# A change to a kernel

A Trainium2 kernel in raw Bass. Each change is traced through the code before it is run; then its result is given, and at the end why.

## The inputs

From the reference program:

~~~python
kernel_name = 'mk_cond_seq_d1_seqx_r2_a3c5b6'
~~~

The reference program's inputs, by name, type and shape:

~~~text
x: float32 [2, 2048, 576]
cond_1152: float32 [2, 576]
L0_cond_w_mod: float32 [576, 3456]
L0_cond_b_mod: float32 [3456]
L0_cond_w_qkv: float32 [576, 1728]
L0_cond_b_qkv: float32 [1728]
L0_cond_g_q: float32 [36]
L0_cond_g_k: float32 [36]
L0_cond_w_proj: float32 [576, 576]
L0_cond_b_proj: float32 [576]
L0_cond_w1: float32 [576, 2304]
L0_cond_b1: float32 [2304]
L0_cond_w2: float32 [2304, 576]
L0_cond_b2: float32 [576]
~~~

## The kernel

This version passes the check below. Parts that the changes do not touch are left out, as marked.

~~~python
import concourse.bass as bass
import numpy as np
from concourse import mybir
from collections import namedtuple
from contextlib import ExitStack
F32 = mybir.dt.float32
F16 = mybir.dt.float16
F32R = mybir.dt.float32r
BF16 = mybir.dt.bfloat16
I32 = mybir.dt.int32
ALU = mybir.AluOpType
ACT = mybir.ActivationFunctionType
AX = mybir.AxisListType
B, N, H = 2, 2048, 576
# ... lines 15 to 18 left out
P = 128
KF = H // P
KT = H - KF * P
KC = KF + 1
# ... lines 23 to 25 left out
NT = N // P
GH = 4
NG = NH // GH
# ... lines 29 to 33 left out
SP = 112
FT = MLP // P
PAIRS = FT // 2
# ... lines 37 to 43 left out
STEPS = NT // 2
UNITS = GH * NCH
LAG = 3
# ... lines 47 to 51 left out
LOW_AT = LAG + 1
# ... lines 53 to 60 left out
class Start:
# ... lines 62 to 64 left out
    def __init__(self, nc, ctx, keep, place, ps, wq, xhi, x, c, w_mod, b_mod, w_qkv, b_qkv, g_q, g_k, b2, gates_dram, mlp_rows):
        sb = lambda n, s, d, at: place("st_" + n, s, d, at)
        sem = lambda n: ctx.enter_context(nc.semaphore("st_" + n))
# ... lines 68 to 259 left out
    def slice_at(self, G, u, late=0):
        return (G, u - 1 - late) if G in (0, 1) and isinstance(u, int) and 1 <= u - late <= self.SLICED else None
# ... lines 262 to 274 left out
    def high_word(self, act, n, i):
# ... lines 276 to 279 left out
        elif i == KF:
# ... lines 281 to 287 left out
    def low_word(self, dve, n, i):
# ... lines 289 to 292 left out
        elif i == KF:
# ... lines 294 to 307 left out
def attention_mlp(nc, keep, place, x, c, w_mod, b_mod, w_qkv, b_qkv, g_q, g_k, b2, sums_dram, den_dram, rden_dram, mods_dram, mlp_rows, out, halves,
                  w_proj, b_proj, w1, b1, w2, gates_dram):
    with ExitStack() as ctx:
        sem = lambda n: ctx.enter_context(nc.semaphore("at_" + n))
        xf = x.rearrange("b n h -> (b n) h")
        GROUPS = B * NG
        TILES = (GROUPS - 1) * NT
# ... lines 315 to 356 left out
        ps = ctx.enter_context(nc.psum_tensor("at_ps", [P, 8, 512], F32))
# ... lines 358 to 370 left out
        scores_ready, exp_done, pv_done = sem("scores"), sem("exp"), sem("pv")
# ... lines 372 to 374 left out
        t_mm, t_sq, t_ssq, t_msq, t_rstd, t_yn, t_yg, t_high, t_low, t_stored = (
            sem("t_" + n) for n in ("mm", "sq", "ssq", "msq", "rstd", "yn", "yg", "high", "low", "stored"))
# ... lines 377 to 379 left out
        w_loaded, w_high, w_low, w_stored = sem("w_loaded"), sem("w_high"), sem("w_low"), sem("w_stored")
        SLICED = NG
        SLICES = Mlp.SLICES
# ... lines 383 to 392 left out
        SPLIT_UNITS = (GROUPS - 1) * UNITS
        splits_before = lambda U: min(U, SPLIT_UNITS) * SPLITS
        ends = Ends(t_mm, t_yn, t_stored, scores_ready, pv_done, exp_done, oT_ready, oT_stored, low_p_used, splits_before(GROUPS * UNITS))
        start = Start(nc, ctx, keep, place, ps, wq, xhi, x, c, w_mod, b_mod, w_qkv, b_qkv, g_q, g_k, b2, gates_dram, mlp_rows)
        rest = Mlp(nc, ctx, keep, place, ps, ends, x, sums_dram, den_dram, rden_dram, out, halves, b1, w2, gates_dram, mlp_rows)
# ... lines 398 to 416 left out
        def _(sp):
# ... lines 418 to 449 left out
            for stored, tiles in zip(tq_stored, STORED):
                sp.wait_ge(stored, 16 * tiles)
# ... lines 452 to 467 left out
            def store_slice(i):
                src, _, places = slices[i]
                for to, part in zip(places, word_of(i)[1:]):
                    sp.dma_start(to, part[0:src.shape[0]]).then_inc(w_stored, 16)
            def unit(G, u):
                U = G * UNITS + u
                if G == STATS_IN and u >= UNITS // 2:
                    load_row(2 * u - UNITS)
                r = hat_lowered(G, u)
                if G in HAT_GROUPS and u == 0:
                    sp.wait_ge(scores_ready, G * UNITS * STEPS)
                    both = start.later[G % 2][:, 2:6, HOLE // 2:HOLE // 2 + HALF]
                    sp.dma_start(both, bcast(mods_dram.rearrange("v (a n) -> (v a) n", a=2), 0, P)).then_inc(n_rows, 16)
                    load_hat(hat_in(G, 1)[1])
                if G == HATS_IN and u == LATE_FROM:
                    sp.wait_ge(scores_ready, (G * UNITS + UNITS // 2) * STEPS)
                    for i, row in enumerate((scale_row[1], shift_row[1])):
                        sp.dma_start(row, bcast(mods_dram.rearrange("v (a n) -> (v a) n", a=2)[2 * i:2 * i + 2], 0, P)).then_inc(n_rows, 16)
                i = U - SLICED * UNITS
                if 0 <= i <= SLICES:
                    if i == 0:
                        sp.wait_ge(n_lo, NT + 1)
                    else:
                        sp.wait_ge(w_low, i)
                        store_slice(i - 1)
                    if i < SLICES:
                        src = slices[i][0]
                        sp.dma_start(xy[0:src.shape[0], 0:src.shape[1]], src).then_inc(w_loaded, 16)
                if G == 1 and u == 0:
                    sp.wait_ge(scores_ready, UNITS * STEPS)
                    sp.wait_ge(start.w_loaded, 16 * 8)
                    start.load_words(sp, 1)
                if G < GROUPS - 1:
                    sp.wait_ge(t_low, U + 2)
                    sp.wait_ge(t_high, 2 * U + 3)
                    if G in HAT_GROUPS and u == HOLE // P:
                        sp.wait_ge(n_turned, 32 * (HAT_FIRST[1] if G == HATS_IN else NT) + 32)
                    sp.dma_start_transpose(qkT[(G + 1) % 2][:, :, bass.ds(u * P, P)],
                                           tstk[:, :, :].rearrange("p e n -> p (e n)")).then_inc(t_stored, 16)
                if U == 0:
# ... lines 508 to 513 stand in the diff
                    load_row(2 * u - UNITS + 1)
                if G == GROUPS - 2 and u == rest.DEN_IN:
# ... lines 516 to 525 stand in the diff
                        load_hat(r + 1)
                    for part, whole in ((hat_hi, xhi), (hat_lo, xlo)):
                        sp.dma_start_transpose(whole[:, :, r * P:(r + 1) * P], part[hat_in(G, u)[2]]).then_inc(n_turned, 16)
            for G in range(GROUPS):
                for u in range(UNITS):
                    unit(G, u)
            store_sums(GROUPS - 1, UNITS - 1)
            sp.wait_ge(oT_stored, OS * (GROUPS * UNITS + OT))
            rest.sync(sp)
        @block.gpsimd
        def _(pool):
            def head(Hh):
                part, h, a = (Hh // GH) % 2, Hh % GH, Hh % 2
                if Hh == 0:
                    pool.wait_ge(raw_ready, RAWS)
                    pool.wait_ge(v_blank, 1)
                else:
                    pool.wait_ge(exp_done, (Hh * NCH - 1) * STEPS + 3)
                if Hh >= 2:
                    pool.wait_ge(low_p_used, (Hh - 1) * NCH * SPLITS)
                rows = v32[:, part * NT + 2 * SPLIT[0]:part * NT + 2 * SPLIT[-1] + 2, h, :]
                pool.tensor_copy(vr[:, a, :, 0:RW], rows).then_inc(v_high, 1)
                pool.tensor_copy(v16[:, a, :, :], rows)
                pool.wait_ge(v_high, Hh + 1)
                pool.tensor_tensor(vr[:, a, :, HP:HP + HD], rows[:, :, 0:HD], vr[:, a, :, 0:HD].bitcast(F32), ALU.subtract).then_inc(head_ready, 1)
            def tile_power(X):
                if X in EPS_BY_POOL:
                    pool.wait_ge(t_ssq, X + 1)
                    pool.tensor_tensor(tssq[:, 1, :], tssq[:, 0, :], keep.head_eps[:, 0:QK], ALU.add).then_inc(t_msq, 1)
                pool.wait_ge(t_msq, X + 1)
                pool.tensor_tensor(tssq[:, 1, :], tssq[:, 1, :], keep.power[:, 0:QK], ALU.pow).then_inc(t_rstd, 1)
            def rstd_of(t):
                pool.wait_ge(mv_ready, t + 1)
                pool.tensor_tensor(rstd[:, 0, :], mv[:, :, 1], keep.eps[:, 0:TPC], ALU.add).then_inc(var_ready, 1)
# ... lines 560 to 604 left out
            for U in range(GROUPS * UNITS):
# ... lines 606 to 623 left out
                if G == GROUPS - 1:
                    rest.gpsimd_early(pool, u)
            rest.gpsimd(pool)
        @block.scalar
        def _(act):
# ... lines 629 to 639 left out
            def keep_sums(U):
                act.wait_ge(low_p_used, splits_before(U))
                act.wait_ge(pv_done, U * STEPS + 1)
# ... lines 643 to 653 left out
            def word_high(i):
                act.wait_ge(w_loaded, 16 * i + 16)
                act.wait_ge(w_stored, 32 * i + 32)
                word, high, _ = word_of(i)
                act.activation(high, word, ACT.Copy, scale=WS).then_inc(w_high, 1)
            def unit(G, u):
# ... lines 660 to 663 left out
                tail, fresh = G < GROUPS - 1, G < GROUPS - 2 or (G == GROUPS - 2 and not at_end)
                row = (G % 2) * NT if at_end else ((G + 1) % 2) * NT + u + 1
                for s in range(STEPS):
                    n = U * STEPS + s
                    act.wait_ge(scores_ready, n + 1)
                    V, t = divmod(n - NP, STEPS)
                    if is_split(V, t):
                        act.wait_ge(low_p_ready, split_number(V, t) + 1)
                    elif V >= 0:
                        act.wait_ge(pv_done, n + 1 - NP + 1)
                    elif n == 0:
# ... lines 675 to 677 left out
                    if s == 0 and 0 < U - SLICED * UNITS <= SLICES:
# ... lines 679 to 696 left out
                    if G == GROUPS - 1:
                        rest.scalar_early(act, u, s)
# ... lines 699 to 794 left out
            for G in range(GROUPS):
                for u in range(UNITS):
                    unit(G, u)
            keep_sums(GROUPS * UNITS)
            rest.scalar(act)
        @block.vector
        def _(dve):
# ... lines 802 to 823 left out
            def round_p(U, s):
                n = split_number(U, s)
                dve.wait_ge(exp_done, U * STEPS + s + 3)
                if n >= NZ:
                    V, k = divmod(n - NZ, SPLITS)
                    dve.wait_ge(pv_done, V * STEPS + SPLIT[k] + 2)
# ... lines 830 to 858 left out
            def unit(G, u):
# ... lines 860 to 863 left out
                tail, fresh = G < GROUPS - 1, G < GROUPS - 2 or (G == GROUPS - 2 and not at_end)
                for s in range(STEPS):
                    n = U * STEPS + s
# ... lines 867 to 869 left out
                    if s == 2 and 0 < U - SLICED * UNITS <= SLICES:
# ... lines 871 to 905 left out
                    if G == GROUPS - 2 and isinstance(u, int) and u == rest.INVERT_IN and s == 2:
                        rest.invert_den(dve, 0)
                    if G == GROUPS - 1:
                        rest.vector_early(dve, u, s)
                        rest.vector_blocks(dve, u, s)
# ... lines 911 to 919 left out
            nc.vector.memset(keep.gate[:, 22:23], 0.0).then_inc(w_stored, 32)
            rest.credits()
# ... lines 922 to 1041 left out
            for G in range(GROUPS):
# ... lines 1043 to 1056 left out
            rest.vector(dve)
        @block.tensor
        def _(pe):
            def scores(G, U, h, qc, s):
                pe.wait_ge(exp_done, U * STEPS + s + 1)
# ... lines 1062 to 1068 left out
                last.then_inc(scores_ready, 1)
            def on_whole(U, s):
                V, t = divmod(U * STEPS + s - LAG, STEPS)
# ... lines 1072 to 1074 left out
            def sums(U, s):
                G, h = U // UNITS, U % UNITS // NCH
                pe.wait_ge(exp_done, U * STEPS + s + 3)
                for a in range(2):
                    last = nc.tensor.matmul(acc[a * HP:a * HP + RW, bank_of(U)], v32[:, (G % 2) * NT + 2 * s + a, h, :], p[:, s % NP, a * CH:(a + 1) * CH],
                                            start=(s == 0), stop=(s == STEPS - 1), skip_group_check=True)
# ... lines 1081 to 1090 left out
            def sums_low(U, s):
                Hh, k, n = U // NCH, SPLIT.index(s), split_number(U, s)
                pe.wait_ge(low_p_ready, n + 1)
                for a in range(2):
                    last = nc.tensor.matmul(acc[a * HP:a * HP + RW, bank_of(U)], v16[:, Hh % 2, 2 * k + a, :], rest_of_p[:, n % NL, a * CH:(a + 1) * CH],
                                            start=False, stop=(s == STEPS - 1), skip_group_check=True)
# ... lines 1097 to 1184 left out
            def attend(G, u):
                h, qc, U = u // NCH, u % NCH, G * UNITS + u
                at_end = u == UNITS - 1
                fresh = G < GROUPS - 2 or (G == GROUPS - 2 and not at_end)
                for s in range(STEPS):
# ... lines 1190 to 1200 left out
                    if s == LOW_AT and 0 < U <= SPLIT_UNITS:
                        for t in SPLIT:
                            sums_low(U - 1, t)
                    V, t = divmod(U * STEPS + s - LAG, STEPS)
                    if is_split(V, t):
                        sums_high(V, t)
                    elif V >= 0:
# ... lines 1208 to 1210 left out
                    if G == GROUPS - 1:
                        rest.tensor_early(pe, u, s)
            for G in range(GROUPS):
                with pe.If(pe_unsafe > 0):
                    with pe.Fori(0, GH * NT) as n:
                        g, h, i = G * GH * NT + n, n // NT, n % NT
                        if G == 0:
                            pe.wait_ge(raw_ready, RAWS)
                            for stored, tiles in zip(tq_stored, STORED):
                                pe.wait_ge(stored, 16 * tiles)
# ... lines 1221 to 1223 left out
                        pe.wait_ge(exp_done, G * UNITS * STEPS + 2)
# ... lines 1225 to 1233 left out
                    pe.nop()
                for u in range(UNITS):
                    attend(G, u)
            for s in range(STEPS - LAG, STEPS):
                sums(GROUPS * UNITS - 1, s)
            rest.tensor(pe)
def head_rows(k):
    f, end = k * P, min((k + 1) * P, H)
    while f < end:
        h, d = f // HD, f % HD
        heads = (end - f) // HD if d == 0 else 0
        width = heads * HD if heads else min(HD - d, end - f)
        yield f - k * P, f - k * P + width, h, max(heads, 1)
        f += width
def w1_places(w1, k, f, n):
    odd, at = divmod(f, FT // 2)
    of = lambda p0, p1, slot: w1[p0:p1, at:at + n, odd, slot, :]
    if k < KF:
        return of(0, P, k), of(0, P, KF + k)
    return tuple(of(side * KT, (side + 1) * KT, 2 * KF) for side in (odd, 1 - odd))
Halves = namedtuple("Halves", "wp w1 w2")
Ends = namedtuple("Ends", "t_mm t_yn t_stored scores_ready pv_done exp_done oT_ready oT_stored low_p_used all_splits")
class Mlp:
    UNITS_DONE = B * NG * UNITS
    TILES = (B * NG - 1) * NT
    CHUNKS = B * NCH
    DW = NH * N // P
    SLICES = KC + 1 + KC * 4
    DEN_IN, INVERT_IN = 12, 14
    MULTIPLY_IN, LOW_IN = ({u: k for k, u in enumerate(at)} for at in ((1, 3, 4, 5, 7), (2, 4, 5, 6, 8)))
    SUMS_AT = {2: 2, 4: 3, 5: 4}
    HIGH_IN = MULTIPLY_IN
    PROJECT_IN = {9 + i: i for i in range(TPC)}
# ... lines 1267 to 1272 stand in the diff
        sb = lambda n, s, d, at: place("ml_" + n, s, d, at)
        sem = lambda n: ctx.enter_context(nc.semaphore("ml_" + n))
        self.nc, self.keep, self.ps, self.ends = nc, keep, ps, ends
        self.xf = x.rearrange("b n h -> (b n) h")
        self.outf = out.rearrange("b n h -> (b n) h")
        self.sums_dram, self.den_dram, self.rden_dram, self.gates_dram, self.mlp_rows = sums_dram, den_dram, rden_dram, gates_dram, mlp_rows
        self.halves, self.b1, self.w2 = halves, b1, w2
        self.wp = sb("wp", [P, 10, H], F16, 0)
        self.ring = sb("ring", [P, RING, BLOCK], F16, 11520)
        self.ohi = sb("ohi", [P, KC, CH], F16, 52992)
        self.olo = sb("olo", [P, KC, CH], F16, 58112)
        held = sb("held", [P, 2 * 3 * CH], F32, 63232)
        self.hat = sb("hat", [P, TPC, 2, KC * P], F16, 63232)
        self.slot = held[:, :].rearrange("p (s v n) -> p s v n", s=2, v=3)
        self.xhi = sb("xhi", [P, KC, CH], F16, 75520)
        self.xlo = sb("xlo", [P, KC, CH], F16, 80640)
        self.shifted = sb("shifted", [P, 2, KC * P], F32, 85760)
        self.gates = sb("gates", [P, 3, H], F32, 90880)
        self.mod = sb("mod", [P, 2, H], F32, 97792)
        self.part = sb("part", [P, 2, H], F32, 103680)
        self.x1 = sb("x1", [P, 2 * TPC, H], F32, 108288)
        self.hid = sb("hid", [P, 7, PAIRS, 2, CH // 2], F16, 126720)
        self.g32 = sb("g32", [P, 2, 2 * CH], F32, 191232)
        self.mix = sb("mix", [P, 5, CH // 2], F32, 199424)
        self.corner = sb("corner", [P, 2, HALF], F32, 204544)
        self.den = [sb(f"den{b}", [P, 2 * self.DW], F32, 207104) for b in range(B)]
        self.w2_in = sb("w2_in", [P, 2, 4, HALF], F32, 75520)
        self.w2_mix = sb("w2_mix", [P, 5, HALF], F32, 176384)
        self.w2_parts = sb("w2_parts", [P, 2, 2, 7, HALF], F16, 182144)
        self.stats = sb("stats", [P, TPC, 2, 6], F32, 209152)
        self.mv = sb("mv", [P, TPC, 2], F32, 209344)
        self.rstd = sb("rstd", [P, 2, TPC], F32, 209376)
        self.b1col = sb("b1col", [P, FT], F32, 209408)
        self.held_loaded, self.x_loaded, self.stored = [sem("held_loaded0"), sem("held_loaded1")], sem("x_loaded"), sem("stored")
        self.den_loaded, self.rden_ready, self.rden_stored = sem("den_loaded"), sem("rden"), sem("rden_stored")
        self.added, self.den_added = sem("added"), sem("den_added")
        self.o_ready, self.ohi_ready, self.olo_ready = sem("o"), sem("ohi"), sem("olo")
        self.pair_ready, self.pair_taken, self.x1_ready = sem("pair"), sem("pair_taken"), sem("x1r")
        self.stats_ready, self.mv_ready, self.var_ready, self.rstd_ready, self.x1b_ready = (
            sem("stats"), sem("mv"), sem("var"), sem("rstd"), sem("x1b"))
        self.hat_step, self.hat_hi, self.hat_lo, self.turned = sem("hat_step"), sem("hat_hi"), sem("hat_lo"), sem("turned")
        self.up_ready, self.gelu_done, self.mixed, self.hhi_ready, self.hlo_ready, self.out_ready = (
            sem("up"), sem("gelu"), sem("mixed"), sem("hhi"), sem("hlo"), sem("outr"))
        self.m_done, self.m_copied, self.down_step = sem("m_done"), sem("m_copied"), sem("down_step")
        self.ring_loaded = [sem(f"ring_loaded{n}") for n in range(RING)]
        self.w2_in_loaded, self.w2_step, self.w2_stored = (sem("w2_" + n) for n in ("in_loaded", "step", "stored"))
        self.gates_loaded, self.b1_loaded = sem("gates_loaded"), sem("b1_loaded")
        self.blank, self.wp_loaded = sem("blank"), sem("wp_loaded")
        self.first_stats, self.first_mv, self.first_var, self.first_rstd = sem("first_stats"), sem("first_mv"), sem("first_var"), sem("first_rstd")
        sides = lambda k: (0,) if k < KF else (0, KT)
        loads = [len(sides(k)) * (2 + len(list(head_rows(k)))) for k in range(KC)]
        self.sides = sides
        self.per_chunk = [sum(loads[a::2]) for a in range(2)]
        self.so_far = [sum(loads[k % 2:k + 1:2]) for k in range(KC)]
    def total(self, k):
        return self.slot[:, k % 2, 0, :]
    def den_half(self, t, b):
        return t[b * NCH:(b + 1) * NCH, :, :].rearrange("c h t -> (c h t)").rearrange("(p n) -> p n", p=P)
    def quarters(self, n):
        return self.g32[:, n % 2, :].rearrange("p (a t) -> p a t", a=4)
    def m_banks(self, idx):
        at = (0, 2, 4, 0, 2, 4, 2)[idx]
        return self.ps[:, at:at + 2, 0:HALF]
    def up_bank(self, f):
        return self.ps[:, (0, 1, 6, 7)[f % 4], :]
    def pair(self, r):
        return self.ps[:, 2 + 2 * (r % 2):4 + 2 * (r % 2), 0:HALF]
    @property
    def early_pair(self):
        return self.ps[:, 6:8, 0:HALF]
    def credits(self):
        for n, (s_, credit) in enumerate(((self.stored, 16), (self.gelu_done, 2))):
            self.nc.vector.memset(self.keep.gate[:, 24 + n:25 + n], 0.0).then_inc(s_, credit)
    def load_sums(self, sp, J, ks):
        for k in ks:
            rows = P if k < KF else KT
            loaded = self.held_loaded[k % 2]
            if k >= 2:
                sp.wait_ge(self.olo_ready, J * KC + k - 1)
            for side in self.sides(k):
                for part in range(2):
                    sp.dma_start(self.slot[side:side + rows, k % 2, part, :],
                                 self.sums_dram[part, J:J + 1, k * P:k * P + rows, :].rearrange("c d t -> (c d) t")).then_inc(loaded, 16)
# ... lines 1356 to 1358 left out
    def load_x(self, sp, J):
        sp.wait_ge(self.stored, 16 * J if J else 16)
# ... lines 1361 to 1366 left out
    def turn_row(self, sp, n):
        i = n % TPC
        sp.wait_ge(self.hat_lo, n + 1)
        for half, part in enumerate((self.xhi, self.xlo)):
            sp.dma_start_transpose(part[:, :, i * P:(i + 1) * P], self.hat[:, i, half, :]).then_inc(self.turned, 16)
    def load_wp(self, sp):
        wp, rows = self.wp, lambda half, r0, r1: self.halves.wp[half, r0:r1, :]
        for half in range(2):
            sp.dma_start(wp[:, half * KF:(half + 1) * KF, :], rows(half, 0, KF * P).rearrange("(k p) n -> p k n", p=P)).then_inc(self.wp_loaded, 16)
            sp.dma_start(wp[half * KT:(half + 1) * KT, 8, :], rows(half, KF * P, H)).then_inc(self.wp_loaded, 16)
        sp.wait_ge(self.blank, 1)
        sp.dma_start(wp[0:KT, 9, :], rows(0, KF * P, H)).then_inc(self.wp_loaded, 16)
        for half, row in ((0, 64), (1, 96)):
            sp.dma_start(wp[row:row + 1, 9, :], rows(half, H, H + 1)).then_inc(self.wp_loaded, 16)
    def load_block(self, sp, J, b):
        n = J * BLOCKS + b
        slot = n % RING
        if b >= RING:
            self.block_used(sp, J, b - RING)
        elif J:
            self.block_used(sp, J - 1, b + BLOCKS - RING)
        if b < W1_BLOCKS:
            width = min(FT - 4 * b, 4) * (2 * KF + 1) * P
            src = self.halves.w1.rearrange("p f a s n -> p (f a s n)")[:, b * 4 * (2 * KF + 1) * P:b * 4 * (2 * KF + 1) * P + width]
        else:
            width, src = BLOCK, self.halves.w2[B_OF[b - W1_BLOCKS]].rearrange("p j h n -> p (j h n)")
        sp.dma_start(self.ring[:, slot, 0:width], src).then_inc(self.ring_loaded[slot], 16)
    def block_used(self, sp, J, b):
        if b < W1_BLOCKS:
            sp.wait_ge(self.up_ready, J * FT + min(4 * b + 4, FT))
        else:
            sp.wait_ge(self.m_done, J * 7 + b - W1_BLOCKS + 1)
    def block(self, pe, J, b):
# ... lines 1400 to 1414 stand in the diff
            for half in range(2):
                sp.dma_start(self.halves.w2[:, :, j, half, :].rearrange("m p n -> p m n"), self.w2_parts[:, j % 2, half, :, :]).then_inc(self.w2_stored, 16)
    def vector_blocks(self, dve, u, s):
        if not 1 <= u <= PAIRS:
            return
        nc, j = self.nc, u - 1
        w, mix = self.w2_in[:, j % 2, :, :], self.w2_mix
        hi, lo = self.w2_parts[:, j % 2, 0, :, :], self.w2_parts[:, j % 2, 1, :, :]
        if s == 0:
            dve.wait_ge(self.w2_in_loaded, 32 * j + 32)
            if j == 0:
                dve.wait_ge(self.ends.low_p_used, self.ends.all_splits)
            else:
                dve.wait_ge(self.w2_step, 4 * j)
            nc.vector.tensor_tensor(mix[:, 0:2, :], w[:, 0:2, :], w[:, 2:4, :], ALU.subtract)
            nc.vector.tensor_tensor(mix[:, 2:4, :], bcast(w[:, 0, :], 1, 2), w[:, 1:4:2, :], ALU.add)
            nc.vector.tensor_tensor(mix[:, 4, :], w[:, 2, :], w[:, 3, :], ALU.add).then_inc(self.w2_step, 1)
        if s == 2:
            if j >= 2:
                dve.wait_ge(self.w2_stored, 32 * j - 32)
            dve.wait_ge(self.w2_step, 4 * j + 1)
            nc.vector.tensor_scalar(hi[:, 0:5, :], mix[:, :, :], WS, None, ALU.mult)
            nc.vector.tensor_scalar(hi[:, 5:7, :], w[:, 0:4:3, :], WS, None, ALU.mult).then_inc(self.w2_step, 1)
        if s == 4:
            dve.wait_ge(self.w2_step, 4 * j + 2)
            nc.vector.scalar_tensor_tensor(out=lo[:, 0:5, :], in0=mix[:, :, :], scalar=WS, in1=hi[:, 0:5, :], op0=ALU.mult, op1=ALU.subtract).then_inc(self.w2_step, 1)
        if s == 6:
            nc.vector.scalar_tensor_tensor(out=lo[:, 5:7, :], in0=w[:, 0:4:3, :], scalar=WS, in1=hi[:, 5:7, :], op0=ALU.mult, op1=ALU.subtract).then_inc(self.w2_step, 1)
    def load_den(self, sp, b):
        for part in range(2):
            sp.dma_start(self.den[b][:, part * self.DW:(part + 1) * self.DW], self.den_half(self.den_dram[part], b)).then_inc(self.den_loaded, 16)
    def store_rden(self, sp, b):
        sp.wait_ge(self.rden_ready, b + 1)
        sp.dma_start(self.den_half(self.rden_dram, b), self.den[b][:, self.DW:2 * self.DW]).then_inc(self.rden_stored, 16)
    def sync_early(self, sp, u):
        ends = self.ends
        if u == 0:
            sp.wait_ge(ends.t_mm, self.TILES)
            sp.wait_ge(ends.t_stored, 16 * self.TILES + 16)
            sp.wait_ge(ends.scores_ready, (self.UNITS_DONE - UNITS) * STEPS)
            sp.wait_ge(self.rden_stored, 16)
            self.load_sums(sp, 0, (0, 1))
            self.load_wp(sp)
        if u == 1:
            sp.wait_ge(ends.pv_done, (self.UNITS_DONE - UNITS) * STEPS + 1)
            self.load_x(sp, 0)
        if u == 8:
            self.load_gates(sp, 0, 0, 3)
            self.load_mod(sp, 0)
        if u == 9:
            with self.nc.allow_non_contiguous_dma(reason="a short vector"):
                for odd in range(2):
                    sp.dma_start(self.b1col.rearrange("p (f a) -> p f a", a=2)[:, :, odd],
                                 self.b1[odd * PAIRS * P:(odd + 1) * PAIRS * P].rearrange("(f p) -> p f", p=P)).then_inc(self.b1_loaded, 16)
        if u in self.SUMS_AT:
            self.load_sums(sp, 0, (self.SUMS_AT[u],))
        if u in self.BLOCK_IN:
            self.load_block(sp, 0, self.BLOCK_IN[u])
        if u - 1 in self.NORMAL_IN:
            self.turn_row(sp, self.NORMAL_IN[u - 1])
    def sync(self, sp):
        quarter = lambda J, a, h: (self.outf[J * CH + a * CH // 2:J * CH + (a + 1) * CH // 2, h * HALF:(h + 1) * HALF].rearrange("(i p) n -> p i n", p=P),
                                   self.x1[:, (J % 2) * TPC + 2 * a:(J % 2) * TPC + 2 * a + 2, h * HALF:(h + 1) * HALF])
        def store(J):
            sp.wait_ge(self.out_ready, 4 * (J + 1))
            sp.dma_start(self.outf[J * CH:(J + 1) * CH, :].rearrange("(i p) n -> p i n", p=P),
                         self.x1[:, (J % 2) * TPC:(J % 2 + 1) * TPC, :]).then_inc(self.stored, 16)
        sp.wait_ge(self.ends.pv_done, self.UNITS_DONE * STEPS + 1)
        sp.wait_ge(self.w2_stored, 32 * PAIRS)
# ... lines 1484 to 1486 left out
        for J in range(self.CHUNKS):
            more = J + 1 < self.CHUNKS
            if J:
                store(J - 1)
            if more:
# ... lines 1492 to 1494 left out
            if more:
# ... lines 1496 to 1509 left out
            for b in range(6, BLOCKS):
                self.load_block(sp, J, b)
                if more and b in self.TURN_BEHIND:
                    for i in self.TURN_BEHIND[b]:
                        self.turn_row(sp, (J + 1) * TPC + i)
            if more:
# ... lines 1516 to 1522 left out
        for n, (a, h) in enumerate(((1, 0), (0, 1), (1, 1), (0, 0))):
            sp.wait_ge(self.out_ready, 4 * last + n + 1)
            sp.dma_start(*quarter(last, a, h)).then_inc(self.stored, 16)
        sp.wait_ge(self.stored, 16 * (self.CHUNKS + 4))
# ... lines 1527 to 1533 left out
    def gpsimd(self, pool):
        pool.wait_ge(self.gates_loaded, 32)
        for J in range(self.CHUNKS):
# ... lines 1537 to 1541 left out
            if J == 0:
                pool.wait_ge(self.ends.pv_done, self.UNITS_DONE * STEPS + 1)
# ... lines 1544 to 1550 left out
    def high_o(self, act, J, k):
        act.wait_ge(self.o_ready, J * KC + k + 1)
        act.copy(self.ohi[:, k, :], self.total(k)).then_inc(self.ohi_ready, 1)
    def hat_high(self, act, n):
        act.wait_ge(self.hat_step, 3 * n + 3)
        act.copy(self.hat[:, n % TPC, 0, :], self.shifted[:, n % 2, :]).then_inc(self.hat_hi, 1)
    def scalar_early(self, act, u, s):
        if u in self.HIGH_IN and s == 7:
            self.high_o(act, 0, self.HIGH_IN[u])
        if u in self.NORMAL_IN and s == 7:
            self.hat_high(act, self.NORMAL_IN[u])
    def scalar(self, act):
        def gelu(J, f):
            m, n = J * FT + f, J * PAIRS + f // 2
            act.wait_ge(self.up_ready, m + 1)
            if n >= 2 and f % 2 == 0:
                act.wait_ge(self.hlo_ready, 3 * n - 3)
            act.activation(self.g32[:, n % 2, (f % 2) * CH:(f % 2 + 1) * CH], self.up_bank(f), ACT.Gelu_apprx_tanh, bias=self.b1col[:, f:f + 1],
                           scale=1.0 / WS).then_inc(self.gelu_done, 1)
        def high(J, j):
            n = J * PAIRS + j
            act.wait_ge(self.gelu_done, 2 * n + 2 + 2)
            act.copy(self.hid[:, 5:7, j, 0, :], self.quarters(n)[:, 0:4:3, :]).then_inc(self.hhi_ready, 1)
            act.wait_ge(self.mixed, 3 * n + 1)
            act.copy(self.hid[:, 0:2, j, 0, :], self.mix[:, 0:2, :]).then_inc(self.hhi_ready, 1)
            act.wait_ge(self.mixed, 3 * n + 3)
            act.copy(self.hid[:, 2:5, j, 0, :], self.mix[:, 2:5, :]).then_inc(self.hhi_ready, 1)
        def take(J, idx, out, rows, quarters):
            if rows:
                act.wait_ge(self.x1_ready, rows)
            if quarters:
                act.wait_ge(self.out_ready, quarters)
            act.wait_ge(self.m_done, 7 * J + idx + 1)
            act.copy(out, self.m_banks(idx)).then_inc(self.m_copied, 1)
        act.wait_ge(self.b1_loaded, 32)
        act.wait_ge(self.w2_stored, 32 * PAIRS)
# ... lines 1587 to 1600 stand in the diff
            take(J, 0, self.part[:, 1, :].rearrange("p (i n) -> p i n", i=2), TPC * (J + 2) if more else TPC * (J + 1), 4 * J)
            take(J, 1, self.corner[:, :, :], 0, 4 * J)
            take(J, 3, self.corner[:, :, :], 0, 4 * J + 1)
    def add_o(self, dve, J, k):
        dve.wait_ge(self.held_loaded[k % 2], 16 * (self.per_chunk[k % 2] * J + self.so_far[k]))
        self.nc.vector.tensor_tensor(self.total(k), self.total(k), self.slot[:, k % 2, 1, :], ALU.add).then_inc(self.added, 1)
    def multiply_o(self, dve, J, k):
        dve.wait_ge(self.added, J * KC + k + 1)
        self.nc.vector.tensor_tensor(self.total(k), self.total(k), self.slot[:, k % 2, 2, :], ALU.mult).then_inc(self.o_ready, 1)
    def low_o(self, dve, J, k):
        rows = P if k < KF else KT
        dve.wait_ge(self.ohi_ready, J * KC + k + 1)
        self.nc.vector.tensor_tensor(self.olo[0:rows, k, :], self.total(k)[0:rows, :], self.ohi[0:rows, k, :], ALU.subtract).then_inc(self.olo_ready, 1)
    def invert_den(self, dve, b):
        dve.wait_ge(self.den_loaded, 16 * 2 * (b + 1))
        self.nc.vector.tensor_tensor(self.den[b][:, 0:self.DW], self.den[b][:, 0:self.DW], self.den[b][:, self.DW:2 * self.DW], ALU.add).then_inc(self.den_added, 1)
        dve.wait_ge(self.den_added, b + 1)
        self.nc.vector.reciprocal(self.den[b][:, self.DW:2 * self.DW], self.den[b][:, 0:self.DW]).then_inc(self.rden_ready, 1)
    def vector_early(self, dve, u, s):
        if u == 0 and s == 2:
            dve.wait_ge(self.ends.t_mm, self.TILES)
            self.nc.vector.memset(self.wp[64:P, 9, :], 0.0).then_inc(self.blank, 1)
            self.nc.vector.memset(self.olo[64:P, KF, :], 1.0)
        if u in self.MULTIPLY_IN and s == 3:
            self.add_o(dve, 0, self.MULTIPLY_IN[u])
        if u in self.MULTIPLY_IN and s == 5:
            self.multiply_o(dve, 0, self.MULTIPLY_IN[u])
        if u in self.LOW_IN and s == 1:
            self.low_o(dve, 0, self.LOW_IN[u])
        if u == 9 and s == 1:
            dve.wait_ge(self.gates_loaded, 32)
            dve.wait_ge(self.x_loaded, 16)
        if u in self.PROJECT_IN and s == 7:
# ... lines 1634 to 1675 left out
    def vector(self, dve):
# ... lines 1677 to 1704 left out
        def hidden(J, j):
            n = J * PAIRS + j
            q, mix, hid = self.quarters(n), self.mix, self.hid
            dve.wait_ge(self.gelu_done, 2 * n + 2 + 2)
            if n:
                dve.wait_ge(self.hlo_ready, 3 * n)
            nc.vector.tensor_tensor(mix[:, 0:2, :], q[:, 0:2, :], bcast(q[:, 3, :], 1, 2), ALU.add).then_inc(self.mixed, 1)
            nc.vector.tensor_tensor(mix[:, 2:4, :], q[:, 1:3, :], q[:, 0:4:3, :], ALU.subtract).then_inc(self.mixed, 1)
            nc.vector.tensor_tensor(mix[:, 4, :], q[:, 0, :], q[:, 2, :], ALU.add).then_inc(self.mixed, 1)
            dve.wait_ge(self.hhi_ready, 3 * n + 1)
            nc.vector.tensor_tensor(hid[:, 5:7, j, 1, :], q[:, 0:4:3, :], hid[:, 5:7, j, 0, :], ALU.subtract).then_inc(self.hlo_ready, 1)
            dve.wait_ge(self.hhi_ready, 3 * n + 2)
            nc.vector.tensor_tensor(hid[:, 0:2, j, 1, :], mix[:, 0:2, :], hid[:, 0:2, j, 0, :], ALU.subtract).then_inc(self.hlo_ready, 1)
            dve.wait_ge(self.hhi_ready, 3 * n + 3)
            nc.vector.tensor_tensor(hid[:, 2:5, j, 1, :], mix[:, 2:5, :], hid[:, 2:5, j, 0, :], ALU.subtract).then_inc(self.hlo_ready, 1)
        def down(J):
            u, v = (self.part[:, n, :].rearrange("p (i n) -> p i n", i=2) for n in range(2))
            c, M = self.corner[:, :, :], self.m_banks
            step, done = 12 * J, 7 * J
            def fold(out, a, b, op):
                nc.vector.tensor_tensor(out, a, b, op).then_inc(self.down_step, 1)
            def finish(of, n, a, h):
                cols = slice(h * HALF, (h + 1) * HALF)
                rows = self.x1[:, (J % 2) * TPC + 2 * a:(J % 2) * TPC + 2 * a + 2, cols]
                dve.wait_ge(self.down_step, step + n - 1)
                fold(of, of, bcast(self.gates[:, 1, cols], 1, 2), ALU.mult)
                dve.wait_ge(self.down_step, step + n)
                nc.vector.tensor_tensor(rows, rows, of, ALU.add).then_inc(self.out_ready, 1)
            dve.wait_ge(self.m_done, done + 2)
            dve.wait_ge(self.m_copied, 3 * J + 2)
            fold(u, v, M(1), ALU.subtract)
            dve.wait_ge(self.m_done, done + 3)
            fold(v, v, M(2), ALU.subtract)
            fold(c, c, M(2), ALU.subtract)
            dve.wait_ge(self.x1b_ready, J + 1)
            if J == NCH:
                dve.wait_ge(self.gates_loaded, 96)
            finish(c, 4, 1, 0)
            dve.wait_ge(self.m_done, done + 4)
            dve.wait_ge(self.m_copied, 3 * J + 3)
            dve.wait_ge(self.down_step, step + 1)
            fold(u, u, M(3), ALU.add)
            dve.wait_ge(self.m_done, done + 5)
            fold(v, v, M(4), ALU.subtract)
            fold(c, c, M(4), ALU.add)
            finish(c, 8, 0, 1)
            dve.wait_ge(self.m_done, done + 6)
            fold(u, u, M(5), ALU.add)
            finish(u, 10, 1, 1)
            dve.wait_ge(self.m_done, done + 7)
            fold(v, v, M(6), ALU.add)
            finish(v, 12, 0, 0)
# ... lines 1757 to 1780 stand in the diff
    def tensor_early(self, pe, u, s):
        if u in self.PROJECT_IN and self.PROJECT_AT[s]:
            i, (n0, n1) = self.PROJECT_IN[u], self.PROJECT_AT[s]
            ops = list(split_products(self.ohi, self.olo, self.wp, slice(i * P, (i + 1) * P), slice(0, H)))
            if n0 == 0:
                if i == 0:
                    pe.wait_ge(self.olo_ready, KC)
                    pe.wait_ge(self.wp_loaded, 16 * 7)
                    pe.wait_ge(self.ends.t_yn, self.TILES + 1)
                else:
                    pe.wait_ge(self.pair_taken, i)
            for n in range(n0, n1):
                l, w = ops[n]
                for half in range(2):
                    last = self.nc.tensor.matmul(self.early_pair[:, half, :], l, w[:, half * HALF:(half + 1) * HALF],
                                                 start=(n == 0), stop=(n == len(ops) - 1))
            if n1 == len(ops):
                last.then_inc(self.pair_ready, 1)
    def tensor(self, pe):
        nc, keep, ends = self.nc, self.keep, self.ends
        def by_token(i, r, ops):
            if r >= 2:
                pe.wait_ge(self.pair_taken, r - 1)
            ops = list(ops)
            for n, (l, w) in enumerate(ops):
                for half in range(2):
                    last = nc.tensor.matmul(self.pair(i)[:, half, :], l, w[:, half * HALF:(half + 1) * HALF],
                                            start=(n == 0), stop=(n == len(ops) - 1))
            last.then_inc(self.pair_ready, 1)
        def project(J, r0):
            pe.wait_ge(self.olo_ready, KC * (J + 1))
            if J > 1:
                pe.wait_ge(self.down_step, 12 * (J - 1))
            for i in range(TPC):
                if J == 1 and i == 1:
                    pe.wait_ge(ends.oT_ready, self.UNITS_DONE + OT)
                by_token(i, r0 + i, split_products(self.ohi, self.olo, self.wp, slice(i * P, (i + 1) * P), slice(0, H)))
        def up(J):
# ... lines 1819 to 1833 left out
            if J == 0:
                pe.wait_ge(ends.exp_done, self.UNITS_DONE * STEPS + 2)
# ... lines 1836 to 1850 left out
        def down(J, turn):
            for idx in range(7):
                w = self.block(pe, J, W1_BLOCKS + idx).rearrange("p (j h n) -> p j h n", j=PAIRS, h=2)
# ... lines 1854 to 1863 left out
                for j in range(PAIRS):
                    if idx == 0:
                        pe.wait_ge(self.hlo_ready, 3 * (J * PAIRS + j + 1))
                    h = self.hid[:, A_OF[idx], j, :, :]
                    for i in range(2):
                        t = slice(i * P, (i + 1) * P)
                        for n, (a, b) in enumerate(((0, 0), (0, 1), (1, 0))):
                            last = nc.tensor.matmul(self.m_banks(idx)[:, i, :], h[:, a, t], w[:, j, b, :],
                                                    start=(j == 0 and n == 0), stop=(j == PAIRS - 1 and n == 2))
                last.then_inc(self.m_done, 1)
        for J in range(self.CHUNKS):
            more = J + 1 < self.CHUNKS
            up(J)
            if more:
                project(J + 1, TPC + TPC * J)
            down(J, more)
# ... lines 1880 to 1892 left out
def dit_block(nc, x, c, w_mod, b_mod, w_qkv, b_qkv, g_q, g_k, w_proj, b_proj, w1, b1, w2, b2, out, o_dram, gates_dram):
    sums_dram = nc.dram_tensor("head_sums", (2, B * NCH, H, CH), F32, kind="Internal").ap()
    den_dram = nc.dram_tensor("head_den", (2, B * NCH, NH, CH), F32, kind="Internal").ap()
    rden_dram = nc.dram_tensor("head_rden", (B * NCH, NH, CH), F32, kind="Internal").ap()
    mlp_rows = nc.dram_tensor("mlp_mod_rows", (B, 2, H), F32, kind="Internal").ap()
    mods_dram = nc.dram_tensor("mod_rows", (2, H), F32, kind="Internal").ap()
    halves = Halves(nc.dram_tensor("w_proj_halves", (2, H + 1, H), F16, kind="Internal").ap(),
                    nc.dram_tensor("w1_halves", (P, FT // 2, 2, 2 * KF + 1, P), F16, kind="Internal").ap(),
                    nc.dram_tensor("w2_halves", (7, P, FT // 2, 2, HALF), F16, kind="Internal").ap())
    with ExitStack() as ctx:
# ... lines 1903 to 1908 left out
        attention_mlp(nc, keep, place, x, c, w_mod, b_mod, w_qkv, b_qkv, g_q, g_k, b2, sums_dram, den_dram, rden_dram, mods_dram, mlp_rows, out, halves,
                      w_proj, b_proj, w1, b1, w2, gates_dram)
_INS = ["x", "cond_1152"] + ["L0_cond_" + n for n in
        ("w_mod", "b_mod", "w_qkv", "b_qkv", "g_q", "g_k", "w_proj", "b_proj", "w1", "b1", "w2", "b2")]
def kernel(**inputs):
# ... lines 1914 to 1924 left out
    gates_dram = nc.dram_tensor("gates_row", (B * 3 * H,), F32, kind="Internal").ap()
    dit_block(nc, *args, out, o_dram, gates_dram)
    return _run(nc, [arrays], core_ids=[0]).results[0]["out_0"]
~~~

## The check

Each version is built for the chip and then run in the instruction-level simulator with its race detector on. The run must end, and the outputs must be finite and agree with the reference within bounds. A version can fail by a data race, a semaphore race, a deadlock, NaN or inf, wrong values, a read of memory that it has not written, or a refusal by the build. The simulator fills memory that was never written with NaN and refuses most reads of bytes that still belong to an earlier tile.

## Change 1, to the kernel above

~~~diff
--- before.py
+++ after.py
@@ -508,6 +508,9 @@
                     start.load_words(sp, 0)
                 if G == GROUPS - 1:
                     rest.sync_blocks(sp, u)
+                    if u == 0:
+                        sp.wait_ge(w_stored, 32 * SLICES + 32)
+                    rest.sync_early(sp, u)
                 if U:
                     store_sums((U - 1) // UNITS, (U - 1) % UNITS)
                 if G == STATS_IN and u >= UNITS // 2:
@@ -516,10 +519,6 @@
                     rest.load_den(sp, 0)
                 if G == GROUPS - 2 and u == UNITS - 1:
                     rest.store_rden(sp, 0)
-                if G == GROUPS - 1:
-                    if u == 0:
-                        sp.wait_ge(w_stored, 32 * SLICES + 32)
-                    rest.sync_early(sp, u)
                 if r is not None:
                     sp.wait_ge(n_lo, r + 2)
                     if r + 1 not in (HAT_FIRST[2], NT):
@@ -1267,6 +1266,7 @@
     PROJECT_AT = (None, (0, 14), None, None, None, None, None, None)
     NORMAL_IN = {10 + i: i for i in range(TPC)}
     ADD_AT, LOW_AT = {1: 2, 2: 3, 4: 4}, {0: 1, 2: 2, 3: 3, 5: 4}
+    LATER = 2
     TURN_BEHIND = {9: (0, 1), 10: (2, 3)}
     BLOCK_IN = {10 + b: b for b in range(RING)}
     def __init__(self, nc, ctx, keep, place, ps, ends, x, sums_dram, den_dram, rden_dram, out, halves, b1, w2, gates_dram, mlp_rows):
@@ -1400,15 +1400,17 @@
         n = J * BLOCKS + b
         pe.wait_ge(self.ring_loaded[n % RING], 16 * (n // RING + 1))
         return self.ring[:, n % RING, :]
+    def load_w2_rows(self, sp, j):
+        for k in range(2):
+            f = j + k * PAIRS
+            sp.dma_start(self.w2_in[:, j % 2, 2 * k:2 * k + 2, :].rearrange("p a n -> p (a n)"), self.w2[f * P:(f + 1) * P, :]).then_inc(self.w2_in_loaded, 16)
     def sync_blocks(self, sp, u):
-        if u < PAIRS:
-            if u == 0:
-                sp.wait_ge(self.ends.scores_ready, (self.UNITS_DONE - UNITS) * STEPS)
-            else:
-                sp.wait_ge(self.w2_step, 4 * u - 3)
-            for k in range(2):
-                f = u + k * PAIRS
-                sp.dma_start(self.w2_in[:, u % 2, 2 * k:2 * k + 2, :].rearrange("p a n -> p (a n)"), self.w2[f * P:(f + 1) * P, :]).then_inc(self.w2_in_loaded, 16)
+        if u == 0:
+            sp.wait_ge(self.ends.scores_ready, (self.UNITS_DONE - UNITS) * STEPS)
+            self.load_w2_rows(sp, 0)
+        elif u < PAIRS:
+            sp.wait_ge(self.w2_step, max(4 * u - 4, 1))
+            self.load_w2_rows(sp, u)
         j = u - 2
         if 0 <= j < PAIRS:
             sp.wait_ge(self.w2_step, min(4 * j + 6, 4 * PAIRS))
@@ -1587,14 +1589,15 @@
         for J in range(self.CHUNKS):
             more = J + 1 < self.CHUNKS
             for j in range(PAIRS):
-                if more and j == (0 if J else 1):
+                late = 0 if J else self.LATER
+                if more and j == (0 if J else self.LATER + 1):
                     self.high_o(act, J + 1, 0)
                     self.high_o(act, J + 1, 1)
                 gelu(J, 2 * j)
                 gelu(J, 2 * j + 1)
                 high(J, j)
-                if more and j in self.ADD_AT:
-                    self.high_o(act, J + 1, self.ADD_AT[j])
+                if more and j - late in self.ADD_AT:
+                    self.high_o(act, J + 1, self.ADD_AT[j - late])
             if more:
                 for i in range(TPC):
                     self.hat_high(act, (J + 1) * TPC + i)
@@ -1757,24 +1760,26 @@
         dve.wait_ge(self.w2_stored, 32 * PAIRS)
         for J in range(self.CHUNKS):
             more = J + 1 < self.CHUNKS
+            late = 0 if J else self.LATER
             if J == 0:
                 dve.wait_ge(self.ends.oT_stored, OS * (self.UNITS_DONE + OT))
-                hidden(J, 0)
+                for j in range(late + 1):
+                    hidden(J, j)
             if more:
                 for k in range(2):
                     self.add_o(dve, J + 1, k)
                     self.multiply_o(dve, J + 1, k)
                 self.low_o(dve, J + 1, 0)
-            for j in range(PAIRS):
-                if J or j:
+            for j in range(late, PAIRS):
+                if J or j > late:
                     hidden(J, j)
                 if J == 0 and j == PAIRS // 2:
                     self.invert_den(dve, 1)
-                if more and j in self.LOW_AT:
-                    self.low_o(dve, J + 1, self.LOW_AT[j])
-                if more and j in self.ADD_AT:
-                    self.add_o(dve, J + 1, self.ADD_AT[j])
-                    self.multiply_o(dve, J + 1, self.ADD_AT[j])
+                if more and j - late in self.LOW_AT:
+                    self.low_o(dve, J + 1, self.LOW_AT[j - late])
+                if more and j - late in self.ADD_AT:
+                    self.add_o(dve, J + 1, self.ADD_AT[j - late])
+                    self.multiply_o(dve, J + 1, self.ADD_AT[j - late])
             if more:
                 project(J + 1, TPC + TPC * J)
             down(J)
~~~

### Trace

1. The hunks, in order.
- SP loop, last group: the `w_stored` wait and `rest.sync_early(sp, u)` move ahead of `store_sums`.
- `LATER = 2` is added.
- `sync_blocks`: loads go through `load_w2_rows`. The wait before row u goes from `w2_step >= 4u-3` to `max(4u-4, 1)`. It touches `w2_in` slot u%2 and `w2_in_loaded`.
- ACT `scalar`: for J=0, `high_o` shifts by two pairs (`ohi_ready`, `o_ready`).
- DVE `vector`: for J=0, `hidden` 0 to 2 run first, and `add_o`, `multiply_o` and `low_o` shift by two.

2. Sizes. H=576 and P=128 give KF=4, KT=64, KC=5. The slicing of `mix`, the seven products and the w1 block widths fit MLP=2304, so FT=18 and PAIRS=9. The line with MLP is left out. `UNITS` is 16 and `STEPS` is 8 if CH=512 and GROUPS=4, so U=48 opens the last group.

3. Moved `sync_early`: can it close a cycle with the later `store_sums`? At u=0 it waits `t_mm`, `t_stored`, `scores_ready` at the group's start, `rden_stored >= 16` and, in `load_wp`, `blank >= 1`, which DVE's memset at u=0, s=2 raises. `store_rden(sp, 0)` was issued in the previous group, and the `w_stored` increments come from slice stores issued in earlier groups plus the 32 credit. None of these needs the store of unit 47.
At u=2, `load_sums` with k=2 waits `olo_ready >= 1`, produced by `low_o` at u=2, s=1. `sync_blocks(2)` already waits `w2_step >= 6`, which is row 1's s=2 operation at u=2, before any store. At u=4 and u=5 the needs are `olo_ready` 2 and 3, both from s=1 of the same unit, again earlier than the s=2 operation already awaited. No cycle is visible. The hat lines for u=11 to 14 are left out, as is the body of `store_sums`.

4. Does the move remove a memory guard? At u=0, `wp` and `slot` are written without the wait inside `store_sums` for unit 47. The explicit `t_mm`, `t_stored` and `scores_ready` waits remain. From u=1 on, `pv_done >= (UNITS_DONE - UNITS) * STEPS + 1` stands in `sync_early`. The neighbours placed at those bytes are in lines left out, so nothing printed shows a conflict.

5. `sync_blocks`, slot reuse: may row u overwrite row u-2 too early? Row j's operations raise `w2_step` four times, at s=0, 2, 4 and 6 of unit j+1, the last with the final read of `w`. Row u needs row u-2's four, which is 4(u-2)+4 = 4u-4. For u=2 that is 4, for u=5 it is 16, for u=8 it is 28. For u=1, `max(0, 1)` = 1 and slot 1 is fresh under the earlier `scores_ready` wait. The bytes in `w2_in` are safely free.

6. `sync_blocks`, the completion semaphore: how many rows can be in flight on `w2_in_loaded`? Each row issues two DMAs of 16, and DVE waits `self.w2_in_loaded, 32 * j + 32`.
Old code, row 2: SP waited `w2_step >= 5`. The fifth increment is row 1's s=0 operation, which DVE issues only after `w2_in_loaded >= 64`. Row 1 had therefore landed before row 2's DMAs could be issued.
New code, row 2: SP waits `w2_step >= 4`, reached by row 0's s=6 operation at u=1. This says only that row 0 is finished. Row 1's two DMAs were issued at u=1 after `w2_step >= 1`, and nothing awaited since shows them complete.

7. Does another SP wait restore it before row 2? Between the two loads SP runs `sync_early(1)`, with `pv_done` and `stored`, and `store_sums` for unit 48. The printed waits do not concern row 1's load. Inside `sync_blocks(2)` the wait for 6 stands after `load_w2_rows(sp, 2)`. In `sync_early(2)` the `olo_ready` wait also follows it.
The only DVE waits on row 1 are at u=2, s=0, later than the fourth increment. So row 2's 32 increments are unordered with DVE's wait for 64.

8. Middle and last trips. Row 3: `sync_blocks(2)` awaited 6, so row 1 has landed, but row 3 needs only 8 and row 2's landing would be shown by 9. Row 5 needs 16, while row 4's landing is shown by 17. Row 8 needs 28, while row 7's landing is shown by 29. `sync_blocks(7)` awaited 26, which covers row 6 only. Each trip from u=2 leaves two rows sharing the semaphore.

9. What can the shared count do? The Trainium skill, "DMA: Bandwidth & Descriptors", states that a DMA's engines finish independently, that completion is not FIFO per issuing engine, and that with two DMAs in flight on one semaphore a wait can pass through the later one's early completions while the earlier data is stale. DVE's wait for 64 can be met by 32 of row 0, some of row 1 and some of row 2. DVE could then read slot 1 while row 1 is still being written. The kernel elsewhere separates such streams: `held_loaded[k % 2]` and `ring_loaded[slot]`.

10. The J=0 shift, deadlock test. DVE runs `hidden` 0, 1, 2, then `add_o`/`multiply_o` for k=0, 1, then `low_o(1, 0)` needing `ohi_ready >= 6`. ACT finishes pairs 0 to 2 and calls `high_o(1, 0)` and `(1, 1)` at j=3, before its gelu, needing only `o_ready`. `low_o(1, 1)` comes at j=2 and is met there. `ADD_AT` lands at j=3, 4, 6 on both engines. `LOW_AT` lands at 2, 4, 5, 7, each after the matching `high_o`. All are below 9, so no chunk is dropped. `hidden` covers 0 to 8 once. `invert_den(dve, 1)` at j=4 still runs. This part closes by the order of both lists.

11. Weighing. The shift of pairs and the slot reuse close. The moved `sync_early` shows no printed cycle. The relaxed wait removes the only proof that the previous row landed before another pair of DMAs raises the same semaphore. That is a matter of ordering, present from row 2 whatever the usual speed. The forecast is a semaphore race on `w2_in_loaded`, with the possible data race on `w2_in` only its consequence.

Verdict before the run: it fails with a semaphore race (chance of passing: 7 in 100).

### Result

The version failed with a semaphore race.

~~~text
SemaphoreRace: DVE (I-15063) waits for semaphore $243 ml_w2_in_loaded >= 64, which can be met by SP (I-1425) (incremented it to 48), SP (I-1426) (incremented it to 64) and also by SP (I-1437) (incremented it to 80), SP (I-1438) (incremented it to 96): on hardware the wait may pass after either.
~~~

## Trying a fix

Step 6 found this: DVE's wait for 64 is row 1's. SP (I-1425) and (I-1426), to 48 and 64, are row 1's loads; (I-1437) and (I-1438), to 80 and 96, are row 2's. Each parity of row needs its own count.

~~~diff
--- before.py
+++ after.py
@@ -1318,4 +1318,5 @@
         self.w2_in_loaded, self.w2_step, self.w2_stored = (sem("w2_" + n) for n in ("in_loaded", "step", "stored"))
         self.gates_loaded, self.b1_loaded = sem("gates_loaded"), sem("b1_loaded")
+        self.row_loaded = [self.w2_in_loaded, self.b1_loaded]
         self.blank, self.wp_loaded = sem("blank"), sem("wp_loaded")
         self.first_stats, self.first_mv, self.first_var, self.first_rstd = sem("first_stats"), sem("first_mv"), sem("first_var"), sem("first_rstd")
@@ -1404,5 +1405,5 @@
         for k in range(2):
             f = j + k * PAIRS
-            sp.dma_start(self.w2_in[:, j % 2, 2 * k:2 * k + 2, :].rearrange("p a n -> p (a n)"), self.w2[f * P:(f + 1) * P, :]).then_inc(self.w2_in_loaded, 16)
+            sp.dma_start(self.w2_in[:, j % 2, 2 * k:2 * k + 2, :].rearrange("p a n -> p (a n)"), self.w2[f * P:(f + 1) * P, :]).then_inc(self.row_loaded[j % 2], 16)
     def sync_blocks(self, sp, u):
         if u == 0:
@@ -1424,5 +1425,5 @@
         hi, lo = self.w2_parts[:, j % 2, 0, :, :], self.w2_parts[:, j % 2, 1, :, :]
         if s == 0:
-            dve.wait_ge(self.w2_in_loaded, 32 * j + 32)
+            dve.wait_ge(self.row_loaded[j % 2], 32 * (j // 2) + 32)
             if j == 0:
                 dve.wait_ge(self.ends.low_p_used, self.ends.all_splits)
@@ -1585,5 +1586,5 @@
             act.wait_ge(self.m_done, 7 * J + idx + 1)
             act.copy(out, self.m_banks(idx)).then_inc(self.m_copied, 1)
-        act.wait_ge(self.b1_loaded, 32)
+        act.wait_ge(self.b1_loaded, 32 * (PAIRS // 2) + 32)
         act.wait_ge(self.w2_stored, 32 * PAIRS)
         for J in range(self.CHUNKS):
~~~

Row u waits for `w2_step >= 4u-4`, so its increments follow DVE's wait for row u-2 on the same semaphore. Odd rows borrow `b1_loaded`, which adds no semaphore: they bring it to 128, and the `b1` loads at u=9 follow `w2_step >= 34`, after row 7's wait. ACT then needs 160. The risks are an unprinted use of either semaphore and a fault of the moved `sync_early` hidden until now; both look modest. Chance of passing: 84 in 100.

The patched version passed the check.

The pass confirms the split by parity; the patched version was not run on a chip. It cures the fault: `w2_step >= 4 * u - 4` orders each row's increments after DVE's wait for row u-2. The change is kept whole. What it gives up is a semaphore for the `b1` loads alone: ACT's wait for 160 now counts the odd rows too, which its wait on `w2_stored` requires anyway. No other printed place needs the same mend.

## Why change 1 failed

The rule is the one step 9 takes from the Trainium skill's "DMA: Bandwidth & Descriptors". An increment that a wait did not count is safe when it is ordered after that wait, or after the increments that the wait counted. Before the change, `4 * u - 3` gave the first of these: that count includes an operation that DVE issues only after its wait for row u-1. From u = 2 on, `4 * u - 4` gives neither. By that page a chip could be harmed, since DVE could read slot 1 half loaded; not run on a chip.

The trace in hindsight. Steps 6 and 7 decided it, and they hold. Step 10 has one false statement: `LOW_AT` entries come "each after the matching `high_o`". The entry at j = 2 is `low_o(1, 1)`, while ACT issues `high_o(1, 1)` at the top of j = 3. DVE waits there without a cycle, since ACT needs only `o_ready` and finished pairs. Step 2's shapes rest partly on left-out lines, and its `GROUPS=4` does not fit the printed ones. `SLICED = NG`, `SLICES` is 26 and the wait `w_stored, 32 * SLICES + 32` stands at u = 0 of the last group, so all slices must be stored before that group. With `GROUPS = B * NG` and 16 units per group, that needs `NG` of at least 3 and `GROUPS` of at least 6. The last group therefore does not open at U=48, and the unit numbers 47 and 48 in steps 3, 4 and 7 are wrong, though their arguments use only the position within the group. Steps 3, 4 and 7 also rest on the unseen `store_sums` body, and step 10 on SP's unseen loads for the next chunk. The patched version keeps the moved `sync_early` and the shifted pairs, so those doubts close for the check only.

To carry over. When a wait before a DMA into a double buffer is relaxed to prove only that the old slot is free, check whether the stricter count also proved that the previous DMA on the same completion semaphore had landed or been waited for. If it did, and nothing else proves it, keep the stricter wait or give each slot in flight its own semaphore.
